# Causal-attention score loop in `attend`: score and exp emission moved into a per-step helper, with a new release token for the stacked Q/K buffers

A Trainium2 kernel in raw Bass, reviewed for correctness before it was run.

## The reference

~~~python
import numpy as np
import jax
import jax.numpy as jnp
def _softmax(x, axis=-1):
    return jax.nn.softmax(x, axis=axis)
def _gelu(x):
    return jax.nn.gelu(x, approximate=True)
def _silu(x):
    return jax.nn.silu(x)
def _sigmoid(x):
    return jax.nn.sigmoid(x)
def _layernorm(x, axis=-1, eps=1e-05):
    m = jnp.mean(x, axis=axis, keepdims=True)
    v = jnp.var(x, axis=axis, keepdims=True)
    return (x - m) / jnp.sqrt(v + eps)
def _scatter_add(tgt, idx, src, axis=0):
    return tgt.at[idx].add(src)
def _segment_sum(src, seg, n):
    return jax.ops.segment_sum(src, seg, n)
kernel_name = 'mk_prb_d1_jaxref_r8_0222c1'
def setup_inputs(seed: int=0):
    np.random.seed(seed)
    _w = jnp.asarray
    def _L0_attn_setup():
        import jax, jax.numpy as jnp
        import numpy as np
        D_MODEL = 256
        N_HEADS = 16
        HEAD_DIM = D_MODEL // N_HEADS
        NEG_BIG = -1e+30
        key = jax.random.key(seed)
        ks = jax.random.split(key, 9)
        B, T = (2, 256)
        s_in = 1.0 / np.sqrt(D_MODEL)
        s_hd = 1.0 / np.sqrt(D_MODEL)
        return {'q_input': jax.random.normal(ks[0], (B, T, D_MODEL), dtype=jnp.float32), 'Wq': jax.random.normal(ks[1], (D_MODEL, D_MODEL), dtype=jnp.float32) * s_in, 'bq': jnp.zeros((D_MODEL,), dtype=jnp.float32), 'Wk': jax.random.normal(ks[2], (HEAD_DIM, D_MODEL), dtype=jnp.float32) * s_in, 'bk': jnp.zeros((HEAD_DIM,), dtype=jnp.float32), 'Wv': jax.random.normal(ks[3], (HEAD_DIM, D_MODEL), dtype=jnp.float32) * s_in, 'bv': jnp.zeros((HEAD_DIM,), dtype=jnp.float32), 'Wo': jax.random.normal(ks[4], (D_MODEL, D_MODEL), dtype=jnp.float32) * s_hd, 'bo': jnp.zeros((D_MODEL,), dtype=jnp.float32)}
    _L0_attn_in = _L0_attn_setup()
    def _L0_ffn_setup():
        import jax, jax.numpy as jnp
        import numpy as np
        H = 256
        M = 176
        E = 32
        TOPK = 6
        G = 8
        TOPK_G = 4
        SH = 2
        B, S = (1, 128)
        key = jax.random.key(seed)
        ks = jax.random.split(key, 9)
        sc = 0.02
        return {'x': jax.random.normal(ks[0], (B, S, H), dtype=jnp.float32), 'w_router': jax.random.normal(ks[1], (H, E), dtype=jnp.float32) * sc, 'corr_bias': jax.random.normal(ks[2], (E,), dtype=jnp.float32) * 0.1, 'gate_w': jax.random.normal(ks[3], (E, H, M), dtype=jnp.float32) * sc, 'up_w': jax.random.normal(ks[4], (E, H, M), dtype=jnp.float32) * sc, 'down_w': jax.random.normal(ks[5], (E, M, H), dtype=jnp.float32) * sc, 'sh_gate_w': jax.random.normal(ks[6], (H, M * SH), dtype=jnp.float32) * sc, 'sh_up_w': jax.random.normal(ks[7], (H, M * SH), dtype=jnp.float32) * sc, 'sh_down_w': jax.random.normal(ks[8], (M * SH, H), dtype=jnp.float32) * sc}
    _L0_ffn_in = _L0_ffn_setup()
    _d = {'L0_attn_q_input': _L0_attn_in['q_input'], 'L0_attn_Wq': _L0_attn_in['Wq'], 'L0_attn_bq': _L0_attn_in['bq'], 'L0_attn_Wk': _L0_attn_in['Wk'], 'L0_attn_bk': _L0_attn_in['bk'], 'L0_attn_Wv': _L0_attn_in['Wv'], 'L0_attn_bv': _L0_attn_in['bv'], 'L0_attn_Wo': _L0_attn_in['Wo'], 'L0_attn_bo': _L0_attn_in['bo'], 'L0_ffn_w_router': _L0_ffn_in['w_router'], 'L0_ffn_corr_bias': _L0_ffn_in['corr_bias'], 'L0_ffn_gate_w': _L0_ffn_in['gate_w'], 'L0_ffn_up_w': _L0_ffn_in['up_w'], 'L0_ffn_down_w': _L0_ffn_in['down_w'], 'L0_ffn_sh_gate_w': _L0_ffn_in['sh_gate_w'], 'L0_ffn_sh_up_w': _L0_ffn_in['sh_up_w'], 'L0_ffn_sh_down_w': _L0_ffn_in['sh_down_w']}
    _x0 = _d['L0_attn_q_input']
    _d['L0_attn_q_input'] = jax.random.normal(jax.random.fold_in(jax.random.key(seed), 1), (4, 512, 256), dtype=_x0.dtype)
    del _x0
    return _d
def reference(L0_attn_q_input, L0_attn_Wq, L0_attn_bq, L0_attn_Wk, L0_attn_bk, L0_attn_Wv, L0_attn_bv, L0_attn_Wo, L0_attn_bo, L0_ffn_w_router, L0_ffn_corr_bias, L0_ffn_gate_w, L0_ffn_up_w, L0_ffn_down_w, L0_ffn_sh_gate_w, L0_ffn_sh_up_w, L0_ffn_sh_down_w):
    def _L0_attn_ref(q_input, Wq, bq, Wk, bk, Wv, bv, Wo, bo):
        import jax, jax.numpy as jnp
        import numpy as np
        D_MODEL = 256
        N_HEADS = 16
        HEAD_DIM = D_MODEL // N_HEADS
        NEG_BIG = -1e+30
        B, T, _ = q_input.shape
        scale = 1.0 / np.sqrt(HEAD_DIM)
        q = (q_input @ Wq.T + bq).reshape(B, T, N_HEADS, HEAD_DIM).transpose(0, 2, 1, 3)
        k = q_input @ Wk.T + bk
        v = q_input @ Wv.T + bv
        pos = jnp.arange(T)
        mask = pos[None, :] < pos[:, None]
        scores = jnp.einsum('bhtd,bsd->bhts', q, k) * scale
        scores = jnp.where(mask[None, None, :, :], scores, NEG_BIG)
        attn = jax.nn.softmax(scores, axis=-1)
        row_valid = jnp.any(mask, axis=-1)
        attn = attn * row_valid[None, None, :, None].astype(attn.dtype)
        out = jnp.einsum('bhts,bsd->bhtd', attn, v)
        out = out.transpose(0, 2, 1, 3).reshape(B, T, D_MODEL)
        out = out @ Wo.T + bo
        return out
    def _L0_ffn_ref(x, w_router, corr_bias, gate_w, up_w, down_w, sh_gate_w, sh_up_w, sh_down_w):
        import jax, jax.numpy as jnp
        import numpy as np
        H = 256
        M = 176
        E = 32
        TOPK = 6
        G = 8
        TOPK_G = 4
        SH = 2
        B, S = (1, 128)
        b, s, h = x.shape
        xf = x.reshape(-1, h)
        T = xf.shape[0]
        logits = xf @ w_router
        scores = jax.nn.sigmoid(logits)
        sfc = scores + corr_bias
        grp = sfc.reshape(T, G, E // G)
        top2, _ = jax.lax.top_k(grp, 2)
        group_scores = top2.sum(-1)
        _, gidx = jax.lax.top_k(group_scores, TOPK_G)
        group_mask = jax.nn.one_hot(gidx, G, dtype=jnp.float32).sum(axis=1) > 0
        score_mask = jnp.repeat(group_mask, E // G, axis=1)
        masked = jnp.where(score_mask, sfc, -jnp.inf)
        _, topk_idx = jax.lax.top_k(masked, TOPK)
        topk_w = jnp.take_along_axis(scores, topk_idx, axis=1)
        combine = jnp.zeros((T, E), dtype=x.dtype).at[jnp.arange(T)[:, None], topk_idx].add(topk_w)
        g = jnp.einsum('th,ehm->etm', xf, gate_w)
        u = jnp.einsum('th,ehm->etm', xf, up_w)
        eo = jnp.einsum('etm,emh->eth', jax.nn.silu(g) * u, down_w)
        routed = jnp.einsum('te,eth->th', combine, eo)
        shared = jax.nn.silu(xf @ sh_gate_w) * (xf @ sh_up_w) @ sh_down_w
        return (routed + shared).reshape(b, s, h)
    x = L0_attn_q_input
    xn = _layernorm(x, axis=-1)
    x = x + _L0_attn_ref(xn, L0_attn_Wq, L0_attn_bq, L0_attn_Wk, L0_attn_bk, L0_attn_Wv, L0_attn_bv, L0_attn_Wo, L0_attn_bo) + _L0_ffn_ref(xn, L0_ffn_w_router, L0_ffn_corr_bias, L0_ffn_gate_w, L0_ffn_up_w, L0_ffn_down_w, L0_ffn_sh_gate_w, L0_ffn_sh_up_w, L0_ffn_sh_down_w)
    return x
_drawn_inputs = setup_inputs
def setup_inputs(seed=0):
    import zlib
    import numpy as np
    out = dict(_drawn_inputs(seed))
    spreads = {'L0_attn_bq': (0.0, 0.594),
     'L0_attn_bk': (0.0, 0.8),
     'L0_attn_bv': (0.0, 0.1),
     'L0_attn_bo': (0.0, 0.1)}
    factors = {'L0_ffn_w_router': 4.273,
     'L0_ffn_corr_bias': 3.63,
     'L0_ffn_gate_w': 3.04,
     'L0_ffn_up_w': 3.011,
     'L0_ffn_down_w': 3.015,
     'L0_ffn_sh_gate_w': 2.975,
     'L0_ffn_sh_up_w': 2.924,
     'L0_ffn_sh_down_w': 2.929}
    for name, (base, spread) in spreads.items():
        noise = np.random.default_rng([zlib.crc32(name.encode()), seed]).standard_normal(out[name].shape)
        drawn = base * np.exp(spread * noise) if base else spread * noise
        out[name] = jnp.asarray(drawn.astype(out[name].dtype))
    for name, factor in factors.items():
        out[name] = (out[name] * factor).astype(out[name].dtype)
    return out
~~~

## The kernel before

This version read memory that it had not written, or went out of bounds:

~~~text
RuntimeError: Attempt to read data for sbuf tensor weights (id: 6) accessed memory that's partially uninitialized
~~~

~~~python
from contextlib import ExitStack
import numpy as np
import concourse.bass as bass
from concourse import mybir
F32 = mybir.dt.float32
BF16 = mybir.dt.bfloat16
F16 = mybir.dt.float16
U32 = mybir.dt.uint32
I32 = mybir.dt.int32
ALU = mybir.AluOpType
ACT = mybir.ActivationFunctionType
AX = mybir.AxisListType.X
P = 128
B, T, D = 4, 512, 256
NTOK = B * T
NT = NTOK // P
IT = T // P
KC = D // P
NH, HD = 16, 16
E, M = 32, 176
MC = M // 2
G, GE = 8, 4
TOPK, TOPG = 6, 4
EARLY = 2
LATE2 = 28
WCOL = KC * 2 * M + 2 * D
GU = KC * 2 * M
NSLOT = (NTOK * TOPK) // P + E - 1
ROW = D + E
HUGE = 3e38
BIG = 1e30
EPS = 1e-5
SCALE = 0.25
ST_GROUP = 4
class Stream:
    def __init__(self, sem):
        self.sem, self.count, self.ops, self.seen = sem, 0, [], {}
    def __call__(self, op, after=(), signal=True):
        waits = []
        for token in after:
            if token is None:
                continue
            sem, value = token
            if self.seen.get(id(sem), 0) < value:
                self.seen[id(sem)] = value
                waits.append((sem, value))
        if signal:
            self.count += 1
        self.ops.append((waits, op, (self.sem, 1) if signal else None))
        return (self.sem, self.count) if signal else None
    def dma(self, op, sem, after=()):
        self(op, after, signal=False)
        sem[1] += 16
        self.ops[-1] = (self.ops[-1][0], op, (sem[0], 16))
        return (sem[0], sem[1])
    def wait(self, after):
        self(None, after, signal=False)
    def play(self, eng):
        for waits, op, inc in self.ops:
            for sem, value in waits:
                eng.wait_ge(sem, value)
            if op is not None:
                ins = op(eng)
                if inc:
                    ins.then_inc(*inc)
def build(nc, x, wq, wk, wvr, wo, bq, bk, bv, bo, cb, wts, sgu, sdn,
          ident, masks, tri, jc, ltri, col, iota, out):
    ctx = ExitStack()
    with ctx:
        def sb(name, shape, dt=F32):
            return ctx.enter_context(nc.sbuf_tensor(name, shape, dt))
        def dsem(name):
            return [ctx.enter_context(nc.semaphore(name)), 0]
        weights = sb("weights", [P, E * WCOL])
        top = [EARLY * WCOL]
        def carve(shape, dt=F32, parts=P):
            n = int(np.prod(shape))
            words = (n * mybir.dt.size(dt) + 31) // 32 * 8
            v = weights[0:parts, top[0]:top[0] + words]
            top[0] += words
            if dt != F32:
                v = v.bitcast(dt)
            v = v[:, 0:n]
            names = "abcd"[:len(shape)]
            if len(shape) > 1:
                v = v.rearrange(f"p ({' '.join(names)}) -> p {' '.join(names)}",
                                **dict(zip(names, shape)))
            return v
        xnT = sb("xnT", [P, KC, NTOK])
        attT = sb("attT", [P, KC, NTOK])
        sgu_sb = sb("sgu_sb", [P, KC, 4 * M])
        sdn_sb = sb("sdn_sb", [MC, 4, D])
        id_sb = sb("id_sb", [P, P])
        bo_sb = sb("bo_sb", [P, D])
        wo_sb = sb("wo_sb", [P, KC, D])
        col_sb = sb("col_sb", [P, 4])
        gidx = sb("gidx", [P, P], U32)
        sidx = sb("sidx", [P, P], U32)
        erow = sb("erow", [1, P], I32)
        wq_sb = carve([KC, D])
        wk_sb = carve([KC, HD])
        wvr_sb = carve([KC, HD + E])
        bq_sb = carve([2])
        bk_sb = carve([1])
        bv_sb = carve([HD])
        cb_sb = carve([E])
        mask_sb = carve([3, P], BF16)
        tri_sb = carve([2, P], BF16)
        jc_sb = carve([E, NT])
        ltri_sb = carve([E, E])
        iota_sb = carve([P], F16)
        xin = carve([4, D])
        xn = carve([4, D])
        stats = carve([NT, 6])
        mv = carve([NT, 2])
        rstd = carve([NT])
        var = carve([NT])
        scores = carve([NT, E])
        sfc = carve([NT, E + 2])
        pairs = carve([2, NT, G])
        gsum = carve([NT, G + 4])
        top8 = carve([NT, 8])
        gsel = carve([NT, G + 4])
        masked = carve([NT, E + 2])
        picked = carve([NT, E + 2])
        sel = carve([NT, E])
        selb = carve([NT, E], BF16)
        comb = carve([NT, E])
        cnt = carve([E])
        cmp_a = carve([E, E])
        ntile = carve([E])
        ends = carve([E])
        offs = carve([E])
        pos = carve([NT, E])
        pos8 = carve([NT, 8])
        posu = carve([NT, 8], U32)
        hiu = carve([NT, 8], U32)
        lou = carve([NT, 8], U32)
        hi = carve([NT, 8])
        lo = carve([NT, 8])
        ecmp = carve([E])
        ecol = carve([2])
        table = carve([P])
        tokid = carve([NT])
        tabm = carve([2, P])
        NOH = IT * TOPK
        oh = carve([NOH, 2, P], F16)
        v_sb = carve([NT, 2 * HD])
        q32 = carve([2, T])
        r32 = carve([2, T])
        parts_sb = carve([2, 3, T], BF16)
        qs = [carve([NH, T], BF16) for _ in range(2)]
        ks = [carve([T], BF16) for _ in range(2)]
        mx = carve([2, NH, IT])
        mrow = carve([3, P])
        mpart = carve([2, 3, P], BF16)
        pexp = [carve([2, T]) for _ in range(4)]
        o_sb = carve([2, T])
        lrec = carve([2, IT, ST_GROUP])
        att = carve([IT, D])
        assert top[0] <= E * WCOL, (top[0] - E * WCOL)
        top[0] = LATE2 * WCOL
        sh_act = carve([2, T])
        sh_h = carve([4, T])
        xres = carve([2, D])
        ores = carve([2, D])
        assert top[0] <= E * WCOL
        slot_at = [0]
        xflat = xnT[:, :, :].rearrange("p a b -> p (a b)")
        def slot_view(n):
            v = xflat[:, slot_at[0]:slot_at[0] + n]
            slot_at[0] += n
            return v
        NXG = 4
        xg = [slot_view(ROW) for _ in range(NXG)]
        xgT = [slot_view(D).rearrange("p (a b) -> p a b", a=KC) for _ in range(2)]
        sg = [slot_view(M) for _ in range(2)]
        hh = [slot_view(M) for _ in range(2)]
        hT = [slot_view(2 * P).rearrange("p (a b) -> p a b", a=2) for _ in range(2)]
        NY = 3
        ys = [slot_view(D) for _ in range(NY)]
        fin = [attT[:, 0, D * i:D * i + D] for i in range(4)]
        assert slot_at[0] <= KC * NTOK
        bank = ctx.enter_context(nc.psum_tensor("bank", [P, 8, 512], F32))
        rows_d = nc.dram_tensor("rows_d", [NTOK, ROW], F32).ap()
        q_d = nc.dram_tensor("q_d", [B, 3, D, T], BF16).ap()
        k_d = nc.dram_tensor("k_d", [B, 3, HD, T], BF16).ap()
        acc_d = [nc.dram_tensor(f"acc_d{i}", [NTOK + P, D], F32).ap() for i in range(2)]
        sems = {n: ctx.enter_context(nc.semaphore(n)) for n in ("pe_s", "act_s", "dve_s", "pool_s", "sp_s")}
        pe, act, dve, pool, sp = (Stream(sems[n]) for n in ("pe_s", "act_s", "dve_s", "pool_s", "sp_s"))
        const_s, const2_s = dsem("const_s"), dsem("const2_s")
        x_s = [dsem(f"x_s{i}") for i in range(4)]
        x_v = x.rearrange("(g t p) d -> g p t d", t=2, p=P)
        x_in = []
        def load_x(g, after=()):
            x_in.append(sp.dma(lambda e, g=g: e.dma_start(xin[:, 2 * (g % 2):2 * (g % 2) + 2, :], x_v[g]),
                               x_s[g % 4], after))
        load_x(0)
        load_x(1)
        for dst, src in ((id_sb[:, :], ident), (wvr_sb, wvr), (wq_sb, wq), (wk_sb, wk), (bq_sb, bq),
                         (bk_sb[0:HD, :], bk), (bv_sb, bv), (cb_sb, cb), (col_sb[:, :], col)):
            consts = act.dma(lambda e, d=dst, s=src: e.dma_start(d, s), const_s)
        for dst, src in ((mask_sb, masks), (tri_sb, tri), (jc_sb, jc), (ltri_sb, ltri), (iota_sb, iota),
                         (bo_sb[:, :], bo), (wo_sb[:, :, :], wo), (sgu_sb[:, :, :], sgu), (sdn_sb[:, :, :], sdn)):
            consts2 = act.dma(lambda e, d=dst, s=src: e.dma_start(d, s), const2_s)
        epsc = pool(lambda e: e.memset(var, -0.5))
        vones = pool(lambda e: e.memset(v_sb, 1.0))
        kones = [dve(lambda e, i=i: e.memset(ks[i][96:128, :], 1.0)) for i in range(2)]
        huge = pool(lambda e: e.memset(sfc, HUGE))
        huge = pool(lambda e: e.memset(masked, HUGE), [huge])
        huge = pool(lambda e: e.memset(gsum, HUGE), [huge])
        row_s = [dsem(f"row_s{i}") for i in range(2)]
        free = [None] * 8
        xnT_ready, xn_read, row_out = [], [None] * 4, [None, None]
        xT_read = [None] * NT
        for g in range(NT // 2):
            for j in range(2):
                t, s = 2 * g + j, 2 * (g % 2) + j
                st = dve(lambda e, t=t, s=s: e.bn_stats(stats[:, t, :], xin[:, s, :]), [x_in[g]])
                ag = dve(lambda e, t=t: e.bn_aggr(mv[:, t, :], stats[:, t, :]), [st])
            ve = pool(lambda e, g=g: e.tensor_scalar(rstd[:, 2 * g:2 * g + 2], mv[:, 2 * g:2 * g + 2, 1], EPS, None, ALU.add), [ag])
            rs = pool(lambda e, g=g: e.tensor_tensor(rstd[:, 2 * g:2 * g + 2], rstd[:, 2 * g:2 * g + 2],
                                                     var[:, 2 * g:2 * g + 2], ALU.pow), [ve, epsc])
            for j in range(2):
                t, s = 2 * g + j, 2 * (g % 2) + j
                nm = dve(lambda e, t=t, s=s: e.tensor_scalar(xn[:, s, :], xin[:, s, :], mv[:, t, 0:1],
                                                             rstd[:, t:t + 1], ALU.subtract, ALU.mult),
                         [rs, xn_read[s], row_out[g % 2]])
                b = t % 4
                for k in range(KC):
                    tr = pe(lambda e, s=s, k=k, b=b: e.transpose(bank[:, b, k * P:(k + 1) * P],
                                                                 xn[:, s, k * P:(k + 1) * P], id_sb[:, :]),
                            [nm, consts, free[b]])
                xn_read[s] = tr
                free[b] = act(lambda e, t=t, b=b: e.copy(
                    xnT[:, :, t * P:(t + 1) * P],
                    bank[:, b, 0:D].rearrange("p (a b) -> p a b", a=KC)), [tr])
                xnT_ready.append(free[b])
            row_out[g % 2] = sp.dma(lambda e, g=g: e.dma_start(
                rows_d[2 * g * P:(2 * g + 2) * P, 0:D].rearrange("(t p) d -> p t d", p=P),
                xn[:, 2 * (g % 2):2 * (g % 2) + 2, :]), row_s[g % 2], [nm])
            if g + 2 < NT // 2:
                load_x(g + 2, [nm])
        w_s = [dsem(f"w_s{i}") for i in range(3)]
        sp.dma(lambda e: e.dma_start(weights[:, 0:EARLY * WCOL], wts[:, 0:EARLY * WCOL]), w_s[0])
        for h in range(2):
            b = 4 + h
            for t in range(8 * h, 8 * h + 8):
                for k in range(KC):
                    mm = pe(lambda e, t=t, k=k, b=b: e.matmul(
                        bank[:, b, (t % 8) * 48:(t % 8) * 48 + 48], xnT[:, k, t * P:(t + 1) * P], wvr_sb[:, k, :],
                        start=(k == 0), stop=(k == KC - 1)), [xnT_ready[t], consts, free[b]],
                        signal=(k == KC - 1))
            vr = bank[:, b, 0:384].rearrange("p (t c) -> p t c", t=8)
            vv = dve(lambda e, h=h, vr=vr: e.tensor_tensor(
                v_sb[:, 8 * h:8 * h + 8, 0:HD], vr[:, :, 0:HD],
                bv_sb.unsqueeze(1).to_broadcast([P, 8, HD]), ALU.add), [mm, vones])
            sc = act(lambda e, h=h, vr=vr: e.activation(scores[:, 8 * h:8 * h + 8, :], vr[:, :, HD:HD + E],
                                                        ACT.Sigmoid), [mm, vv])
            free[b] = sc
        v_ready = vv
        qk_s = [dsem(f"qk_s{i}") for i in range(2)]
        stk_s = [dsem(f"stk_s{i}") for i in range(4)]
        stacked = [None] * B
        parts_free = [None, None]
        QP, KP = (0, 0, 1, 1, 0, 2), (0, 1, 0, 1, 2, 0)
        st_read = [None] * B
        wrote_qk = [[] for _ in range(B)]
        u = 0
        for b in range(B):
            for c in range(KC + 1):
                bk_ = u % 2 + 6
                rows = P if c < KC else HD
                for k in range(KC):
                    w = wq_sb[:, k, c * P:(c + 1) * P] if c < KC else wk_sb[:, k, :]
                    mm = pe(lambda e, w=w, k=k, b=b, r=rows, q=bk_: e.matmul(
                        bank[0:r, q, :], w, xnT[:, k, b * T:(b + 1) * T], start=(k == 0), stop=(k == KC - 1)),
                        [xnT_ready[4 * b + 3], free[bk_]], signal=(k == KC - 1))
                i = u % 2
                bias = bq_sb[:, c:c + 1] if c < KC else bk_sb[0:HD, 0:1]
                sc_ = SCALE if c < KC else 1.0
                free[bk_] = q1 = dve(lambda e, r=rows, q=bk_, i=i, bias=bias, s=sc_: e.tensor_scalar(
                    q32[0:r, i, :], bank[0:r, q, :], bias, s, ALU.add, ALU.mult), [mm, parts_free[i]])
                h1 = act(lambda e, r=rows, i=i: e.copy(parts_sb[0:r, i, 0, :], q32[0:r, i, :]), [q1, parts_free[i]])
                r1 = dve(lambda e, r=rows, i=i: e.tensor_tensor(r32[0:r, i, :], q32[0:r, i, :],
                                                                parts_sb[0:r, i, 0, :], ALU.subtract), [h1])
                m1 = act(lambda e, r=rows, i=i: e.copy(parts_sb[0:r, i, 1, :], r32[0:r, i, :]), [r1])
                l1 = dve(lambda e, r=rows, i=i: e.tensor_tensor(parts_sb[0:r, i, 2, :], r32[0:r, i, :],
                                                                parts_sb[0:r, i, 1, :], ALU.subtract), [m1])
                dst = q_d[b, :, c * P:(c + 1) * P, :] if c < KC else k_d[b]
                parts_free[i] = sp.dma(lambda e, dst=dst, r=rows, i=i: e.dma_start(
                    dst.rearrange("a p t -> p a t"), parts_sb[0:r, i, :, :]), qk_s[i], [l1])
                wrote_qk[b].append(parts_free[i])
                u += 1
        def stack(b):
            for r in range(6):
                sp.dma(lambda e, r=r, b=b: e.dma_start(
                    qs[b % 2][16 * r:16 * r + 16, :, :],
                    q_d[b, QP[r]].rearrange("(d h) t -> d h t", h=NH)), stk_s[b % 4],
                    wrote_qk[b] + [st_read[b - 2] if b >= 2 else None])
                stacked[b] = sp.dma(lambda e, r=r, b=b: e.dma_start(
                    ks[b % 2][16 * r:16 * r + 16, :], k_d[b, KP[r]]), stk_s[b % 4])
        stack(0)
        stack(1)
        cb_b = cb_sb.unsqueeze(1).to_broadcast([P, NT, E])
        s1 = dve(lambda e: e.tensor_tensor(sfc[:, :, 0:E], scores, cb_b, ALU.add), [sc, huge])
        grp = sfc[:, :, 0:E].rearrange("p t (g k) -> p t g k", k=GE)
        first = True
        prev = s1
        for a, c in ((0, 1), (0, 2), (0, 3), (1, 2), (1, 3), (2, 3)):
            dst = gsum[:, :, 0:G] if first else pairs[:, 0]
            prev = dve(lambda e, a=a, c=c, d=dst: e.tensor_tensor(d, grp[:, :, :, a], grp[:, :, :, c], ALU.add), [prev])
            if not first:
                prev = dve(lambda e: e.tensor_tensor(gsum[:, :, 0:G], gsum[:, :, 0:G], pairs[:, 0], ALU.max), [prev])
            first = False
        for t in range(NT):
            m8 = dve(lambda e, t=t: e.max(top8[:, t, :], gsum[:, t, :]), [prev])
        for t in range(NT):
            gm = dve(lambda e, t=t: e.match_replace(gsel[:, t, :], top8[:, t, :], gsum[:, t, :], HUGE), [m8])
        g1 = dve(lambda e: e.tensor_scalar(gsel[:, :, 0:G], gsel[:, :, 0:G], HUGE, None, ALU.is_ge), [gm])
        g2 = dve(lambda e: e.tensor_scalar(gsel[:, :, 0:G], gsel[:, :, 0:G], -1.0, BIG, ALU.add, ALU.mult), [g1])
        mk = dve(lambda e: e.tensor_tensor(
            masked[:, :, 0:E].rearrange("p t (g k) -> p t g k", k=GE), grp,
            gsel[:, :, 0:G].unsqueeze(3).to_broadcast([P, NT, G, GE]), ALU.add), [g2])
        for t in range(NT):
            m8 = dve(lambda e, t=t: e.max(top8[:, t, :], masked[:, t, :]), [mk])
        for t in range(NT):
            pk = dve(lambda e, t=t: e.match_replace(picked[:, t, :], top8[:, t, :], masked[:, t, :], HUGE), [m8])
        sl = dve(lambda e: e.tensor_scalar(sel, picked[:, :, 0:E], HUGE, None, ALU.is_ge), [pk])
        slb = dve(lambda e: e.tensor_copy(selb, sel), [sl])
        cm = dve(lambda e: e.tensor_tensor(comb, sel, scores, ALU.mult), [sl])
        comb_s = dsem("comb_s")
        rows_full = sp.dma(lambda e: e.dma_start(rows_d[:, D:ROW].rearrange("(t p) e -> p t e", p=P), comb),
                           comb_s, [cm])
        selb2 = selb.rearrange("p t e -> p (t e)")
        pe(lambda e: e.matmul(bank[:, 4, :], tri_sb[:, 0, :], selb2, start=True, stop=True,
                              skip_group_check=True),
           [slb, consts2, free[4]], signal=False)
        for t in range(NT - 1):
            n = NT - 1 - t
            rk = pe(lambda e, t=t, n=n: e.matmul(
                bank[:, 4, (t + 1) * E:].rearrange("p (t e) -> p t e", e=E), tri_sb[:, 1, :],
                selb[:, t, :].unsqueeze(1).to_broadcast([P, n, E]), start=False, stop=True,
                skip_group_check=True), signal=(n == 1))
        tot = pe(lambda e: e.matmul(bank[:, 5, :], tri_sb[:, 1, :], selb2, start=True, stop=True), [free[5]])
        c1 = dve(lambda e: e.tensor_reduce(cnt, bank[:, 5, :].rearrange("p (t e) -> p e t", e=E), AX, ALU.add), [tot])
        free[5] = c1
        ca = cmp_a[:, :, 0:NT]
        c2 = dve(lambda e: e.tensor_tensor(ca, cnt.unsqueeze(2).to_broadcast([P, E, NT]), jc_sb, ALU.is_gt), [c1, consts2])
        c3 = dve(lambda e: e.tensor_reduce(ntile, ca, AX, ALU.add), [c2])
        c4 = dve(lambda e: e.tensor_tensor(cmp_a, ltri_sb, ntile.unsqueeze(1).to_broadcast([P, E, E]), ALU.mult), [c3])
        c5 = dve(lambda e: e.tensor_reduce(offs, cmp_a, AX, ALU.add), [c4])
        c6 = dve(lambda e: e.tensor_tensor(ends, offs, ntile, ALU.add), [c5])
        c7 = dve(lambda e: e.tensor_scalar(offs, offs, float(P), 1.0, ALU.mult, ALU.add), [c6])
        p1 = dve(lambda e: e.tensor_tensor(pos, bank[:, 4, :].rearrange("p (t e) -> p t e", e=E),
                                           offs.unsqueeze(1).to_broadcast([P, NT, E]), ALU.add), [rk, c7])
        free[4] = p1
        p2 = dve(lambda e: e.tensor_tensor(pos, pos, sel, ALU.mult), [p1])
        for t in range(NT):
            p3 = dve(lambda e, t=t: e.max(pos8[:, t, :], pos[:, t, :]), [p2])
        p4 = dve(lambda e: e.tensor_scalar(posu[:, :, 0:TOPK], pos8[:, :, 0:TOPK], -1.0, None, ALU.add), [p3])
        p5 = dve(lambda e: e.tensor_scalar(hiu[:, :, 0:TOPK], posu[:, :, 0:TOPK], 7, None, ALU.logical_shift_right), [p4])
        p6 = dve(lambda e: e.tensor_scalar(lou[:, :, 0:TOPK], posu[:, :, 0:TOPK], P - 1, None, ALU.bitwise_and), [p4])
        p7 = dve(lambda e: e.tensor_copy(hi[:, :, 0:TOPK], hiu[:, :, 0:TOPK]), [p5])
        p8 = dve(lambda e: e.tensor_copy(lo[:, :, 0:TOPK], lou[:, :, 0:TOPK]), [p6])
        e1 = dve(lambda e: e.tensor_scalar(ecmp, ends, col_sb[:, 0:1], None, ALU.is_le), [c6])
        e2 = dve(lambda e: e.tensor_reduce(ecol[:, 0:1], ecmp, AX, ALU.add), [e1])
        e3 = dve(lambda e: e.tensor_scalar(ecol[:, 1:2], ecol[:, 0:1], float(E - 1), None, ALU.min), [e2])
        e4 = pe(lambda e: e.matmul(bank[0:1, 5, 0:P], ecol[:, 1:2], id_sb[:, :], start=True, stop=True), [e3, free[5]])
        experts = dve(lambda e: e.tensor_copy(erow[:, :], bank[0:1, 5, 0:P]), [e4])
        free[5] = experts
        oh_read = [None]
        def one_hots(b):
            for q in range(NOH):
                t, k = b * IT + q // TOPK, q % TOPK
                pool(lambda e, q=q, t=t, k=k: e.tensor_scalar(
                    oh[:, q, 0, :], iota_sb, hi[:, t, k:k + 1], None, ALU.is_equal), [p8, oh_read[0], consts2])
                last = pool(lambda e, q=q, t=t, k=k: e.tensor_scalar(
                    oh[:, q, 1, :], iota_sb, lo[:, t, k:k + 1], tokid[:, t:t + 1], ALU.is_equal, ALU.mult), [tk])
            return last
        tk = None
        for t in range(NT):
            tk = pool(lambda e, t=t: e.tensor_scalar(tokid[:, t:t + 1], col_sb[:, 0:1], float(t * P + 1), None, ALU.add), [consts])
        def table_part(b, marked):
            for q in range(NOH):
                mm = pe(lambda e, q=q: e.matmul(bank[:, 7, 0:P], oh[:, q, 1, :], oh[:, q, 0, :],
                                                start=(q == 0), stop=(q == NOH - 1)),
                        [marked, free[7]], signal=(q == NOH - 1))
            oh_read[0] = mm
            if b == 0:
                free[7] = dve(lambda e: e.tensor_copy(table, bank[:, 7, 0:P]), [mm])
            else:
                free[7] = dve(lambda e: e.tensor_tensor(table, bank[:, 7, 0:P], table, ALU.add), [mm, free[7]])
            return free[7]
        S_BANKS, O_BANK, X_BANK = (4, 5), 6, 7
        unit = [0]
        red = [None] * B
        def max_units(b):
            units = []
            for i in range(IT):
                nh = (4, 2, 1, 1)[i]
                for h0 in range(0, NH, nh):
                    units.append((i, h0, nh))
            def run(i, h0, nh):
                sbk = S_BANKS[unit[0] % 2]
                unit[0] += 1
                w = (i + 1) * P
                for h in range(h0, h0 + nh):
                    o = (h - h0) * w
                    pe(lambda e, h=h, o=o: e.matmul(
                        bank[:, sbk, o:o + w], qs[b % 2][0:96, h, i * P:(i + 1) * P], ks[b % 2][0:96, 0:w],
                        start=True, stop=True, skip_group_check=True), [stacked[b], free[sbk]], signal=False)
                    mm = pe(lambda e, o=o: e.matmul(
                        bank[:, sbk, o + w - P:o + w], mask_sb[:, 0, :], mask_sb[:, 1, :],
                        start=False, stop=True, skip_group_check=True), [consts2], signal=(h == h0 + nh - 1))
                red[b] = free[sbk] = dve(lambda e: e.tensor_reduce(
                    mx[:, b % 2, h0:h0 + nh, i],
                    bank[:, sbk, 0:nh * w].rearrange("p (h s) -> p h s", h=nh), AX, ALU.max),
                    [mm, max_read[b % 2]])
            return [lambda a=a: run(*a) for a in units]
        max_s = [dsem(f"max_s{i}") for i in range(2)]
        max_read, mpart_free, max_in = [None, None], [None, None], [None] * B
        def max_rows(b):
            i = b % 2
            n = NH * IT
            cl = dve(lambda e: e.tensor_scalar(mx[:, i], mx[:, i], -BIG / 10, -1.0, ALU.max, ALU.mult), [red[b]])
            tr = pe(lambda e: e.transpose(bank[0:n, X_BANK, 0:P], mx[:, i].rearrange("p h i -> p (h i)"),
                                          id_sb[:, :]), [cl, free[X_BANK]])
            max_read[i] = tr
            m0 = free[X_BANK] = dve(lambda e: e.tensor_copy(mrow[0:n, 0, :], bank[0:n, X_BANK, 0:P]), [tr])
            h1 = dve(lambda e: e.tensor_copy(mpart[0:n, i, 0, :], mrow[0:n, 0, :]), [m0, mpart_free[i]])
            r1 = dve(lambda e: e.tensor_tensor(mrow[0:n, 1, :], mrow[0:n, 0, :], mpart[0:n, i, 0, :], ALU.subtract), [h1])
            m1 = dve(lambda e: e.tensor_copy(mpart[0:n, i, 1, :], mrow[0:n, 1, :]), [r1])
            l1 = dve(lambda e: e.tensor_tensor(mpart[0:n, i, 2, :], mrow[0:n, 1, :], mpart[0:n, i, 1, :], ALU.subtract), [m1])
            for j in range(3):
                mpart_free[i] = max_in[b] = sp.dma(lambda e, j=j: e.dma_start(
                    qs[i][96 + j:97 + j, :, :].rearrange("p h (i t) -> p (h i) t", t=P),
                    mpart[0:n, i, j, :]), max_s[i], [l1])
        NPX = 4
        p_free = [None] * NPX
        o_free = [None, None]
        att_free = [None]
        pu, su = [0], [0]
        attT_ready = [None] * B
        def attend(b, between):
            i2 = b % 2
            pending = []
            steps = [(g, j) for g in range(NH // ST_GROUP) for j in range(IT)]
            per = -(-len(between) // len(steps)) if between else 0
            for n, (g, j) in enumerate(steps):
                c0, w = j * P, T - j * P
                made = []
                for pair in range(2):
                    s2 = su[0] % 2
                    su[0] += 1
                    px = pu[0] % NPX
                    pu[0] += 1
                    for hh_ in range(2):
                        h = g * ST_GROUP + pair * 2 + hh_
                        sbk = 2 * s2 + hh_
                        pe(lambda e, h=h, sbk=sbk: e.matmul(
                            bank[:, sbk, 0:w], ks[i2][0:99, c0:c0 + P], qs[i2][0:99, h, c0:T],
                            start=True, stop=True, skip_group_check=True),
                            [max_in[b], free[2 * s2], kones[i2]], signal=False)
                        mm = pe(lambda e, sbk=sbk: e.matmul(
                            bank[:, sbk, 0:P], mask_sb[:, 0, :], mask_sb[:, 2, :],
                            start=False, stop=True, skip_group_check=True), signal=(hh_ == 1))
                    ex = act(lambda e, s2=s2, px=px: e.activation(
                        pexp[px][:, :, 0:w], bank[:, 2 * s2:2 * s2 + 2, 0:w], ACT.Exp), [mm, p_free[px]])
                    free[2 * s2] = ex
                    made.append((px, ex))
                for f in between[n * per:(n + 1) * per]:
                    f()
                pending.append((g, j, made))
                if len(pending) > 1:
                    value(b, *pending.pop(0))
            while pending:
                value(b, *pending.pop(0))
            st_read[b] = mm
            for half in range(2):
                for i in range(2 * half, 2 * half + 2):
                    for c in range(KC):
                        tr = pe(lambda e, i=i, c=c: e.transpose(
                            bank[:, X_BANK, ((i % 2) * KC + c) * P:((i % 2) * KC + c + 1) * P],
                            att[:, i, c * P:(c + 1) * P], id_sb[:, :]), [att_done[0], free[X_BANK]])
                free[X_BANK] = act(lambda e, half=half: e.copy(
                    attT[:, :, b * T + half * 2 * P:b * T + (half + 1) * 2 * P].rearrange("p c (i t) -> p i c t", t=P),
                    bank[:, X_BANK, :].rearrange("p (i c t) -> p i c t", i=2, c=KC)), [tr])
            att_free[0] = tr
            attT_ready[b] = free[X_BANK]
        att_done = [None]
        def value(b, g, j, made):
            c0, w = j * P, T - j * P
            for hh_ in range(ST_GROUP):
                px, ex = made[hh_ // 2]
                mm = pe(lambda e, hh_=hh_, px=px: e.matmul(
                    bank[32 * hh_:32 * hh_ + 32, O_BANK, c0:T], v_sb[:, b * IT + j, :],
                    pexp[px][:, hh_ % 2, 0:w], start=(j == 0), stop=True, skip_group_check=True),
                    [ex, v_ready, free[O_BANK]], signal=(hh_ == ST_GROUP - 1))
            for px, _ in made:
                p_free[px] = mm
            if j < IT - 1:
                return
            s = g % 2
            ev = dve(lambda e: e.tensor_copy(o_sb[:, s, :], bank[:, O_BANK, :]), [mm, o_free[s]])
            free[O_BANK] = ev
            for i in range(IT):
                tr = pe(lambda e, i=i: e.transpose(bank[:, X_BANK, i * P:(i + 1) * P],
                                                   o_sb[:, s, i * P:(i + 1) * P], id_sb[:, :]),
                        [ev, free[X_BANK]], signal=(i == IT - 1))
            o_free[s] = tr
            o4 = bank[:, X_BANK, :].rearrange("p (i h c) -> p i h c", i=IT, h=ST_GROUP)
            d1 = dve(lambda e: e.tensor_scalar(lrec[:, s], o4[:, :, :, HD], 1.0 / BIG, None, ALU.max), [tr])
            d2 = dve(lambda e: e.reciprocal(lrec[:, s], lrec[:, s]), [d1])
            att_done[0] = free[X_BANK] = dve(lambda e: e.tensor_tensor(
                att[:, :, g * 64:g * 64 + 64].rearrange("p i (h c) -> p i h c", h=ST_GROUP),
                o4[:, :, :, 0:HD], lrec[:, s].unsqueeze(3).to_broadcast([P, IT, ST_GROUP, HD]), ALU.mult),
                [d2, att_free[0]])
        for f in max_units(0):
            f()
        max_rows(0)
        for b in range(B):
            marked = one_hots(b)
            attend(b, max_units(b + 1) if b + 1 < B else [])
            if b + 2 < B:
                stack(b + 2)
            if b + 1 < B:
                max_rows(b + 1)
            table_ready = table_part(b, marked)
        t1 = dve(lambda e: e.tensor_scalar(gidx[:, :], table, -1.0, 0.0, ALU.add, ALU.max), [table_ready])
        t2 = dve(lambda e: e.tensor_scalar(tabm[:, 0], table, 0.0, col_sb[:, 1:2], ALU.is_equal, ALU.mult), [t1])
        t3 = dve(lambda e: e.tensor_scalar(tabm[:, 1], table, -1.0, None, ALU.add), [t2])
        indices = dve(lambda e: e.tensor_tensor(sidx[:, :], tabm[:, 0], tabm[:, 1], ALU.add), [t3])
        quiet = [(s.sem, s.count) for s in (pe, act, dve, pool)] + [rows_full, parts_free[0], parts_free[1],
                                                                   row_out[0], row_out[1], mpart_free[0], mpart_free[1]]
        sp.dma(lambda e: e.dma_start(weights[:, EARLY * WCOL:LATE2 * WCOL], wts[:, EARLY * WCOL:LATE2 * WCOL]),
               w_s[1], quiet)
        res_s = [dsem(f"res_s{i}") for i in range(2)]
        acc_s = [dsem(f"acc_s{i}") for i in range(2)]
        act_free, h_free = [None, None], None
        res_free, out_free = [None, None], [None, None]
        n_sh = 0
        for b in range(B):
            for c in range(4):
                for up in range(2):
                    pb = up + 2 * (c % 2)
                    for k in range(KC):
                        mm = pe(lambda e, c=c, up=up, k=k, b=b, pb=pb: e.matmul(
                            bank[0:MC, pb, :], sgu_sb[:, k, up * 2 * M + c * MC:up * 2 * M + (c + 1) * MC],
                            xnT[:, k, b * T:(b + 1) * T], start=(k == 0), stop=(k == KC - 1)),
                            [free[pb], quiet[1], quiet[2]], signal=(k == KC - 1))
                s = c % 2
                sa = act(lambda e, s=s, pb=pb: e.activation(sh_act[0:MC, s, :], bank[0:MC, pb - 1, :], ACT.Silu),
                         [mm, act_free[s]] + quiet)
                free[pb - 1] = sa
                hm = dve(lambda e, s=s, c=c, pb=pb: e.tensor_tensor(
                    sh_h[0:MC, c, :], sh_act[0:MC, s, :], bank[0:MC, pb, :], ALU.mult), [sa, h_free] + quiet)
                act_free[s] = free[pb] = hm
            for i in range(IT):
                t = b * IT + i
                r, ob = t % 2, 4 + t % 2
                xr = sp.dma(lambda e, r=r, t=t: e.dma_start(xres[:, r, :], x[t * P:(t + 1) * P, :]),
                            res_s[r], [res_free[r]] + quiet)
                for c in range(4):
                    pe(lambda e, c=c, i=i, ob=ob: e.matmul(
                        bank[:, ob, 0:D], sh_h[0:MC, c, i * P:(i + 1) * P], sdn_sb[:, c, :],
                        start=(c == 0), stop=False), [hm, free[ob]], signal=False)
                for k in range(KC):
                    mm = pe(lambda e, k=k, t=t, ob=ob: e.matmul(
                        bank[:, ob, 0:D], attT[:, k, t * P:(t + 1) * P], wo_sb[:, k, :],
                        start=False, stop=(k == KC - 1)), [attT_ready[b]], signal=(k == KC - 1))
                h_free = mm
                a1 = dve(lambda e, r=r, ob=ob: e.tensor_tensor(ores[:, r, :], bank[:, ob, 0:D], xres[:, r, :],
                                                               ALU.add), [mm, xr, out_free[r]])
                free[ob] = res_free[r] = a1
                a2 = dve(lambda e, r=r: e.tensor_tensor(ores[:, r, :], ores[:, r, :], bo_sb[:, :], ALU.add), [a1])
                out_free[r] = sp.dma(lambda e, r=r, t=t: e.dma_start(acc_d[0][t * P:(t + 1) * P, :], ores[:, r, :]),
                                     acc_s[r], [a2])
        sh_done = mm
        zero_s = dsem("zero_s")
        zr = dve(lambda e: e.memset(ores[:, 0, :], 0.0), out_free)
        for t in range(NT + 1):
            zeroed = sp.dma(lambda e, t=t: e.dma_start(acc_d[1][t * P:(t + 1) * P, :], ores[:, 0, :]), zero_s, [zr])
        zeroed = sp.dma(lambda e: e.dma_start(acc_d[0][NTOK:NTOK + P, :], ores[:, 0, :]), zero_s)
        late2 = sp.dma(lambda e: e.dma_start(weights[:, LATE2 * WCOL:], wts[:, LATE2 * WCOL:]), w_s[2], [zeroed])
        loaded = [(w_s[0][0], 16), (w_s[1][0], 16), late2]
        g_s = [dsem(f"g_s{i}") for i in range(NXG)]
        y_s = [dsem(f"y_s{i}") for i in range(2)]
        gathered, xg_free = [None] * NSLOT, [None] * NXG
        added = [list(out_free) + [zeroed], [zeroed]]
        def gather(i):
            s = i % NXG
            gathered[i] = pool.dma(lambda e, i=i, s=s: e.indirect_dma_start(
                out=xg[s], out_offset=None, in_=rows_d[:, :],
                in_offset=bass.IndirectOffsetOnAxis(ap=gidx[:, i:i + 1], axis=0)),
                g_s[s], [xg_free[s], indices, rows_full, sh_done] + row_out)
        regs = {}
        def expert_of(s, i, name, emax=E - 1):
            def load(e, i=i):
                regs[name, i] = e.value_load(erow[0:1, i:i + 1], min_val=0, max_val=emax)
            s.ops.append(([], lambda e, f=load: f(e), None))
        y_free = [None] * NY
        for i in range(2):
            gather(i)
        xT_free, sg_free, hh_free, hT_free = [None] * 2, [None] * 2, [None] * 2, [None] * 2
        wflat = weights
        stage = {}
        def slot_a(i):
            s, s2 = i % NXG, i % 2
            tb = s2
            for k in range(KC):
                tr = pe(lambda e, k=k: e.transpose(bank[:, tb, k * P:(k + 1) * P], xg[s][:, k * P:(k + 1) * P],
                                                   id_sb[:, :]), [gathered[i], free[tb]], signal=(k == KC - 1))
            free[tb] = cp = act(lambda e: e.copy(xgT[s2], bank[:, tb, 0:D].rearrange("p (a b) -> p a b", a=KC)),
                                [tr, xT_free[s2], sh_done])
            return tr, cp
        def slot_b(i, cp):
            s2 = i % 2
            gb = 2 + s2
            expert_of(pe, i, "pe")
            for k in range(KC):
                mm = pe(lambda e, k=k, i=i: e.matmul(
                    bank[:, gb, 0:2 * M], xgT[s2][:, k, :],
                    wflat[:, bass.ds(regs["pe", i] * WCOL + k * 2 * M, 2 * M)],
                    start=(k == 0), stop=(k == KC - 1)), [cp, free[gb]] + loaded + [experts], signal=(k == KC - 1))
            xT_free[s2] = mm
            sa = act(lambda e: e.activation(sg[s2], bank[:, gb, 0:M], ACT.Silu), [mm, sg_free[s2]])
            hm = dve(lambda e: e.tensor_tensor(hh[s2], sg[s2], bank[:, gb, M:2 * M], ALU.mult), [sa, hh_free[s2]])
            sg_free[s2] = free[gb] = hm
            return hm
        def slot_c(i, hm):
            s2 = i % 2
            hb = 4 + s2
            for k in range(2):
                tr = pe(lambda e, k=k: e.transpose(bank[0:MC, hb, k * P:(k + 1) * P],
                                                   hh[s2][:, k * MC:(k + 1) * MC], id_sb[:, :]),
                        [hm, free[hb]], signal=(k == 1))
            hh_free[s2] = tr
            cp = dve(lambda e: e.tensor_copy(hT[s2][0:MC], bank[0:MC, hb, 0:2 * P].rearrange("p (a b) -> p a b", a=2)),
                     [tr, hT_free[s2]])
            free[hb] = cp
            return cp
        def slot_d(i, cp):
            s, s2, y = i % NXG, i % 2, i % NY
            yb = 6 + s2
            for k in range(2):
                mm = pe(lambda e, k=k, i=i: e.matmul(
                    bank[:, yb, 0:D], hT[s2][0:MC, k, :],
                    wflat[0:MC, bass.ds(regs["pe", i] * WCOL + GU + k * D, D)],
                    start=(k == 0), stop=(k == 1)), [cp, free[yb]], signal=(k == 1))
            hT_free[s2] = mm
            expert_of(dve, i, "dve")
            dve.ops.append(([], lambda e: None, None))
            yw = dve(lambda e, i=i: e.tensor_scalar(ys[y], bank[:, yb, 0:D], xg[s][:, bass.ds(regs["dve", i] + D, 1)],
                                                    None, ALU.mult), [mm, y_free[y], experts])
            free[yb] = yw
            xg_free[s] = yw
            a = i % 2
            y_free[y] = pool.dma(lambda e, i=i: e.indirect_dma_start(
                out=acc_d[a][:, :], out_offset=bass.IndirectOffsetOnAxis(ap=sidx[:, i:i + 1], axis=0),
                in_=ys[y], in_offset=None, compute_op=ALU.add), y_s[a], [yw] + added[a])
            added[a] = [y_free[y]]
        A, Bq, Cq = {}, {}, {}
        for i in range(NSLOT + 3):
            if i < NSLOT:
                A[i] = slot_a(i)[1]
            if 0 <= i - 2 < NSLOT:
                Cq[i - 2] = slot_c(i - 2, Bq.pop(i - 2))
            if 0 <= i - 1 < NSLOT:
                Bq[i - 1] = slot_b(i - 1, A.pop(i - 1))
            if 0 <= i - 2 < NSLOT:
                slot_d(i - 2, Cq.pop(i - 2))
            if i + 2 < NSLOT:
                gather(i + 2)
        f_s = [dsem(f"f_s{i}") for i in range(2)]
        o_s = [dsem(f"o_s{i}") for i in range(2)]
        done = [None, None]
        for t in range(NT):
            r = t % 2
            for a in range(2):
                ld = sp.dma(lambda e, a=a, r=r, t=t: e.dma_start(fin[2 * r + a], acc_d[a][t * P:(t + 1) * P, :]),
                            f_s[r], added[0] + added[1] + [done[r]])
            ad = dve(lambda e, r=r: e.tensor_tensor(fin[2 * r], fin[2 * r], fin[2 * r + 1], ALU.add), [ld])
            done[r] = sp.dma(lambda e, r=r, t=t: e.dma_start(out[t * P:(t + 1) * P, :], fin[2 * r]), o_s[r], [ad])
        sp.wait(done)
        block = ctx.enter_context(nc.Block())
        block.sync(sp.play)
        block.scalar(act.play)
        block.vector(dve.play)
        block.gpsimd(pool.play)
        block.tensor(pe.play)
def chunked(a, k):
    return np.ascontiguousarray(a.reshape(k, a.shape[0] // k, -1).transpose(1, 0, 2))
def constants():
    import ml_dtypes
    bf = ml_dtypes.bfloat16
    p = np.arange(P)
    ident = np.eye(P, dtype=np.float32)
    masks = np.zeros((P, 3, P), np.float32)
    masks[:, 0] = np.eye(P)
    masks[:, 1] = np.where(p[None, :] < p[:, None], 0.0, -BIG)
    masks[:, 2] = masks[:, 1].T
    tri = np.ones((P, 2, P), np.float32)
    tri[:, 0] = p[:, None] < p[None, :]
    jc = np.broadcast_to(np.arange(NT, dtype=np.float32) * P, (P, E, NT))
    ltri = np.broadcast_to((np.arange(E)[None, :] < np.arange(E)[:, None]).astype(np.float32), (P, E, E))
    col = np.zeros((P, 4), np.float32)
    col[:, 0] = p
    col[:, 1] = NTOK + 1 + p
    iota = np.broadcast_to(p.astype(np.float16), (P, P))
    return dict(ident=ident, masks=masks.astype(bf), tri=tri.astype(bf), jc=jc, ltri=ltri, col=col, iota=iota)
def kernel(**inputs):
    import concourse.bacc as bacc
    from concourse.bass_utils import run_bass_kernel_spmd
    a = {k.removeprefix("L0_").removeprefix("attn_").removeprefix("ffn_"): np.asarray(v) for k, v in inputs.items()}
    def rows(v):
        return np.broadcast_to(v, (P, v.shape[0]))
    wq = a["Wq"].reshape(NH, HD, D).transpose(1, 0, 2).reshape(D, D)
    bq = a["bq"].reshape(NH, HD).T.reshape(KC, P).T
    gu = np.stack([a["gate_w"], a["up_w"]], 2).reshape(E, KC, P, 2 * M).transpose(2, 0, 1, 3).reshape(P, E, GU)
    dn = a["down_w"].reshape(E, 2, MC, D).transpose(2, 0, 1, 3).reshape(MC, E, 2 * D)
    dn = np.concatenate([dn, np.zeros((P - MC, E, 2 * D), dn.dtype)], 0)
    wts = np.concatenate([gu, dn], 2).reshape(P, E * WCOL)
    arrays = dict(
        x=a["q_input"].reshape(NTOK, D),
        wq=chunked(wq.T, KC), wk=chunked(a["Wk"].T, KC),
        wvr=chunked(np.concatenate([a["Wv"].T, a["w_router"]], 1), KC),
        wo=chunked(a["Wo"].T, KC), bq=bq, bk=a["bk"].reshape(HD, 1), bv=rows(a["bv"]), bo=rows(a["bo"]),
        cb=rows(a["corr_bias"]), wts=wts,
        sgu=chunked(np.concatenate([a["sh_gate_w"], a["sh_up_w"]], 1), KC), sdn=chunked(a["sh_down_w"], 4),
        **constants())
    arrays = {f"in_{k}": np.ascontiguousarray(v) for k, v in arrays.items()}
    nc = bacc.Bacc("TRN2", target_bir_lowering=False, num_devices=1)
    args = [nc.dram_tensor(k, v.shape, mybir.dt.from_np(v.dtype), kind="ExternalInput").ap()
            for k, v in arrays.items()]
    y = nc.dram_tensor("out_y", (NTOK, D), F32, kind="ExternalOutput").ap()
    build(nc, *args, y)
    r = run_bass_kernel_spmd(nc, [arrays], core_ids=[0])
    return r.results[0]["out_y"].reshape(B, T, D)
~~~

## The change

The instruction streams are recorded as lambdas and played later. The change therefore gives each (head group, key block) step its own function `scores_of(g, j)`, so that the key offset `c0` and the width `w` belong to that step. The one-step software pipeline stays: scores and exp of step n+1 are issued before the value matmuls of step n, with max-pass units placed between them. The token that lets `stack(b + 2)` overwrite `qs`/`ks` is now the last exp of the batch instead of the last mask matmul.

~~~diff
--- before.py
+++ after.py
@@ -443,12 +443,9 @@
         pu, su = [0], [0]
         attT_ready = [None] * B
         def attend(b, between):
             i2 = b % 2
-            pending = []
-            steps = [(g, j) for g in range(NH // ST_GROUP) for j in range(IT)]
-            per = -(-len(between) // len(steps)) if between else 0
-            for n, (g, j) in enumerate(steps):
+            def scores_of(g, j):
                 c0, w = j * P, T - j * P
                 made = []
                 for pair in range(2):
                     s2 = su[0] % 2
@@ -468,16 +465,22 @@
                     ex = act(lambda e, s2=s2, px=px: e.activation(
                         pexp[px][:, :, 0:w], bank[:, 2 * s2:2 * s2 + 2, 0:w], ACT.Exp), [mm, p_free[px]])
                     free[2 * s2] = ex
                     made.append((px, ex))
+                return made
+            pending = []
+            steps = [(g, j) for g in range(NH // ST_GROUP) for j in range(IT)]
+            per = -(-len(between) // len(steps)) if between else 0
+            for n, (g, j) in enumerate(steps):
+                made = scores_of(g, j)
                 for f in between[n * per:(n + 1) * per]:
                     f()
                 pending.append((g, j, made))
                 if len(pending) > 1:
                     value(b, *pending.pop(0))
             while pending:
                 value(b, *pending.pop(0))
-            st_read[b] = mm
+            st_read[b] = made[-1][1]
             for half in range(2):
                 for i in range(2 * half, 2 * half + 2):
                     for c in range(KC):
                         tr = pe(lambda e, i=i, c=c: e.transpose(
~~~

## The check

The check is the build for the chip, then a run in the instruction-level simulator with its race detector on. The run must end, and the outputs must be finite and agree with the reference within bounds. The ways it can end:

A. it passes
B. a data race: two accesses to the same memory (SBUF, PSUM or DRAM) that nothing orders, a PSUM bank conflict among them
C. a semaphore race: a wait that different increments can meet, or an increment or clear that is not ordered with a wait and can change what the wait sees
D. deadlock or hang: instructions wait on each other for ever, whether the build finds the cycle, the simulator stops, or the run times out
E. NaN or inf turns up in an output or on the way
F. wrong values: finite, but they differ from the reference by more than the check allows
G. a read of memory that was never written or still holds another tile's data, or an access out of bounds
H. the build refuses the kernel: no space, an operand or instruction that the hardware rules do not allow, or a check of the builder such as low-precision accumulation
I. the chip stops the program with an error

## The review, before the run

**What the change repairs.** Every recorded lambda runs in `Stream.play`, after all loops have ended. Before, `c0` and `w` were locals of `attend`, so every score matmul and exp used the last values, `c0=384, w=128`. `value` has its own locals and read `pexp[px][:, hh_ % 2, 0:w]` with `w=512` at j=0. Columns 128..511 were unwritten, and `pexp` is carved from `weights`, which matches the reported error. In `scores_of`, `c0` and `w` are per call, while `h`, `sbk`, `s2` and `px` are bound as defaults.

**Other late bindings.** `run`, `value`, `max_rows` and `slot_a..d` close only over per-call locals. Build-level loops bind by default argument. `regs["pe", i]` is filled in play order on the same engine. None left.

**`st_read[b] = made[-1][1]`.** `made` survives the loop as the last step. Its exp waits for the last mask matmul, and PE completes in order, so all reads of `qs`/`ks` for batch b are over, max pass included. No use of `mm` remains in `attend`.

**pexp ring.** Each step takes two of four buffers. Step n+2 reuses those of step n, and `value(n)` has set `p_free` before `scores_of(n+2)` is emitted. Safe.

**PSUM.**
- Banks 0..3: both banks of a pair are released by the exp, through `free[2 * s2]`. First use of banks 1 and 3 is covered because PE already waited for every `xnT_ready`.
- Banks 4/5: max units, released by the reduce. Bank 6 is released by `ev`; bank 7 is handed through `free[X_BANK]`.
- The output bank opens with `start=(j == 0)` per 32-partition head. The Trainium skill's PSUM page says such a start clears bits only for that bank and the quadrants written, so the four heads stay independent. Later j add into columns already set.
- Exp at `w=512` reads two adjacent banks, 1024 values per partition, and writes exactly [2, 512].

**Row maxima.** Three DMAs fill rows 96..98 of `qs` for all 64 (h, i) rows, and `max_in[b]` is the third (48, then 96). The rewrite follows PE's `tr`, which is behind the previous batch's reads.

**Stacking.** Twelve DMAs per batch give 192 on a semaphore of its own. `max_units(2)` in `attend(1)` looks up `stacked[2]` after `stack(2)` exists. There are 44 units over 16 steps; `per=3` gives 48 places.

**Deadlock.** Every wait names a token created earlier in build order, so the streams have a common order. SP's `stack(2)` waits only for `wrote_qk[2]` and `attend(0)`.

**Region reuse.** Early carve ends at word 37272 of 38912. The carve of `sh_act`, `sh_h` and `xres` starts at 34048 over `pexp`, `o_sb` and `att`; ACT, DVE and SP wait on `quiet` first. The three weight loads cover 0..2432..34048..38912. The last follows `zeroed`, which follows every read of `ores` and `sh_h`.

**Expert phase.** NSLOT is 127, and the sum of ceil(count/128) cannot exceed that. `xg` has four slots, and `gather(i+2)` waits for `yw(i-2)`. Scatters alternate between two accumulators, each waiting for its predecessor. Indices in one scatter are unique, since pads go to rows NTOK+p. PE and DVE have waited past `experts` before any `value_load`.

**Numerics.** Row 0 gives -1e30+1e29, exp 0, sum clamped to 1e-30, output 0. No infinity appears. Token ids up to 2048 are exact in fp16. Six bf16 products and a three-part maximum keep near-fp32 scores. Top-4 and top-6 selection with HUGE fillers works out.

**Least trusted place.** The code behind the first `value` call: its addressing, the dynamic weight slices and the accumulating scatters. The earlier error stopped the run before any of it. A near tie in routing could also flip an expert, but fp32 logits make that rare.

Chances: A 80%, B 5%, C 1%, D 2%, E 2%, F 5%, G 3%, H 1%, I 1%.

Forecast: A

## The result

The version passed the check.

## Why

**The repair itself.** Two runs decide the main point. The earlier version stopped with "Attempt to read data for sbuf tensor weights (id: 6) accessed memory that's partially uninitialized"; this one passed, and the diff touches only `attend`.

The streams keep lambdas, and `Stream.play` calls them after `build` has recorded everything. With `c0, w = j * P, T - j * P` as plain locals of `attend`, every score matmul and exp of a batch saw the last step, `c0=384` and `w=128`. `value` has locals of its own, so at `j=0` it read `pexp[px][:, hh_ % 2, 0:w]` with `w=512`, though only 128 columns had been written.

Now each call of `scores_of(g, j)` owns one `c0` and `w`. What changes within a call is bound by default (`h=h, sbk=sbk`, `s2=s2, px=px`), and writer and reader use the same width.

**The release of `qs`/`ks`.** `stack(b + 2)` waits for `st_read[b] = made[-1][1]`, the last exp. That exp waits for the last mask matmul, which stands after every score matmul of the batch on PE.

The small slip here would be to leave `st_read[b] = mm`. `attend` no longer assigns `mm`, so the name would reach `build`'s own `mm`, the last Q/K projection matmul. No Python error would follow. `stack(2)` would then refill `qs[0]` and `ks[0]` with no order against batch 0's score matmuls (not run).

**The pexp ring.** Each step takes two of four buffers. `if len(pending) > 1` lets step n+1 be recorded before `value` of step n, and step n+2 only after it. So `p_free[px] = mm` is set before the exp that reuses the buffer is recorded with `[mm, p_free[px]]`. One more step of lookahead would pick up an old token and could overwrite live probabilities (not run).

**PSUM.** A pair of score banks is given back by its exp: `free[2 * s2] = ex`. The output bank opens with `start=(j == 0)` over all 512 columns. Its four heads sit at partitions `32 * hh_`, one quadrant each, so no head's start clears another's written bits. Later j write only columns `c0:T`, which are already set.

**Max units.** A batch has 4 + 8 + 16 + 16 = 44 units. With `per = 3` over 16 steps there are 48 places, so none is dropped.

**Reuse of `weights`.** The early carve ends at word 37272 of 38912. The load of words 2432 to 34048 and the first writes to `sh_act`, `sh_h` and `xres` wait for `quiet`. The load from 34048 on follows `zeroed`, which follows the last use of `ores`. Starting the load of words 2432 to 34048 without `quiet` could put weights over live attention data (not run).

**Expert phase.** `gather(i + 2)` carries `xg_free[s]`, set by `yw` of slot i-2. A slot holds tokens of one expert, each once, and padding rows scatter to NTOK+p, so no scatter repeats an index. Each scatter waits for the previous one into the same accumulator.

**Fully masked row.** The clamp at -BIG/10 makes the exponent about -9e29, exp gives 0, and the sum is held at 1e-30, so the output is 0 without infinity.

**Not settled.** The error text does not name the instruction that read the unwritten bytes. No run removes a single token, so whether each wait is needed rests on reading. How close the values come to the bounds is not shown.

## On a chip

No run on a chip is shown. The Trainium skill's page on PSUM says that a start which clears another group's bits gives wrong numbers and no error, so the sharing of bank 6 by four heads still needs a comparison with the reference there. Its ScalarE page reports `exp` off by up to 165 ULP on inputs in [1,2) and a table switch costing about 2.7 µs; nothing shown tells how the simulator treats either.

## The review in hindsight

The forecast was right, at 80% for A. The deciding step was to link the earlier error to the change: lambdas run in `Stream.play`, so `c0` and `w` had the last step's values while `value` read `w=512`. The review then checked that in `scores_of` "`c0` and `w` are per call", and went through the remaining closures for the same mistake before it wrote "None left."

It also followed the new token instead of trusting it: the exp waits for the last mask matmul, and PE completes in order. It noted that "No use of `mm` remains in `attend`", which is the line that matters, since a leftover `mm` would have resolved silently to `build`'s variable.

The place it trusted least, everything behind the first `value` call, was well chosen: the earlier run showed nothing about that code. It supported its reading with counts, such as 127 slots, 44 units against 48 places, and words 37272 and 34048. No real flaw stands out.

## What to carry to other kernels

Where instructions are recorded as lambdas and played later, list every free name of each lambda and ask what it holds after all loops have ended. Compare the slice the writer will really use with the slice the reader uses; a mismatch here showed up as a read of partly unwritten memory. When a loop body moves into a helper, look again at each name still used outside it, since a name that is no longer assigned there can resolve to an outer variable without an error. An early stop proves nothing about the code behind it, so trace that part in full.
